# A change to a kernel

A Trainium2 kernel in raw Bass for eight cores. Each change is traced through the code before it is run; then its result is given, and at the end why.

## The inputs

From the reference program:

~~~python
kernel_name = 'mk_prb_d1_jaxref_2048_5a4065'
def setup_inputs(seed: int = 0):
    np.random.seed(seed)
    _w = jnp.asarray
    def _L0_attn_setup():
        import jax, jax.numpy as jnp
        import numpy as np
        NUM_HEADS = 16
        LN_EPS = 1e-05
        def _rope(x):
            S, D = (x.shape[-2], x.shape[-1])
            rot = D // 2
            inv_freq = 1.0 / 10000.0 ** (jnp.arange(0, rot, 2, dtype=jnp.float32) / rot)
            ang = jnp.arange(S, dtype=jnp.float32)[:, None] * inv_freq[None, :]
            ang = jnp.repeat(ang, 2, axis=-1)
            cos, sin = (jnp.cos(ang), jnp.sin(ang))
            xr, xp = (x[..., :rot], x[..., rot:])
            x1, x2 = (xr[..., 0::2], xr[..., 1::2])
            rot_half = jnp.stack((-x2, x1), axis=-1).reshape(xr.shape)
            xr = xr * cos + rot_half * sin
            return jnp.concatenate([xr, xp], axis=-1)
        key = jax.random.key(seed)
        k1, k2, k3 = jax.random.split(key, 3)
        B, S, D = (4, 2048, 2048)
        X = jax.random.normal(k1, (B, S, D), dtype=jnp.float32)
        ln_w = jnp.ones((D,), dtype=jnp.float32)
        ln_b = jnp.zeros((D,), dtype=jnp.float32)
        W_in = jax.random.normal(k2, (D, 3 * D), dtype=jnp.float32) * 0.02
        W_out = jax.random.normal(k3, (D, D), dtype=jnp.float32) * 0.02
        return {'X': X, 'ln_w': ln_w, 'ln_b': ln_b, 'W_in': W_in, 'W_out': W_out}
    _L0_attn_in = _L0_attn_setup()
    def _L0_ffn_setup():
        import jax, jax.numpy as jnp
        import numpy as np
        ZERO_POINT = 128.0
        def _dequant(wq, scale):
            return (wq.astype(jnp.float32) - ZERO_POINT) * scale[:, None]
        key = jax.random.key(seed)
        ks = jax.random.split(key, 7)
        H, I = (2048, 8192)
        B, S = (2, 2048)
        hidden_state = jax.random.normal(ks[0], (B, S, H), dtype=jnp.float32)
        gate_w = jax.random.randint(ks[1], (I, H), 0, 256, dtype=jnp.int32)
        up_w = jax.random.randint(ks[2], (I, H), 0, 256, dtype=jnp.int32)
        down_w = jax.random.randint(ks[3], (H, I), 0, 256, dtype=jnp.int32)
        gate_scale = jax.random.uniform(ks[4], (I,), dtype=jnp.float32) * 0.02
        up_scale = jax.random.uniform(ks[5], (I,), dtype=jnp.float32) * 0.02
        down_scale = jax.random.uniform(ks[6], (H,), dtype=jnp.float32) * 0.02
        return {'hidden_state': hidden_state, 'gate_w': gate_w, 'gate_scale': gate_scale, 'up_w': up_w, 'up_scale': up_scale, 'down_w': down_w, 'down_scale': down_scale}
    _L0_ffn_in = _L0_ffn_setup()
    _d = {
        "L0_attn_X": _L0_attn_in["X"],
        "L0_attn_ln_w": _L0_attn_in["ln_w"],
        "L0_attn_ln_b": _L0_attn_in["ln_b"],
        "L0_attn_W_in": _L0_attn_in["W_in"],
        "L0_attn_W_out": _L0_attn_in["W_out"],
        "L0_ffn_gate_w": _L0_ffn_in["gate_w"],
        "L0_ffn_gate_scale": _L0_ffn_in["gate_scale"],
        "L0_ffn_up_w": _L0_ffn_in["up_w"],
        "L0_ffn_up_scale": _L0_ffn_in["up_scale"],
        "L0_ffn_down_w": _L0_ffn_in["down_w"],
        "L0_ffn_down_scale": _L0_ffn_in["down_scale"],
    }
    _x0 = _d["L0_attn_X"]
    _d["L0_attn_X"] = jax.random.normal(jax.random.fold_in(jax.random.key(seed), 1), (4, 2048, 2048), dtype=_x0.dtype)
    del _x0
    return _d
~~~

## The kernel

This version passes the check below. Parts that the changes do not touch are left out, as marked.

~~~python
import math
from contextlib import ExitStack
import numpy as np
import ml_dtypes
import concourse.bass as bass
import concourse.mybir as mybir
from concourse.bass_utils import run_bass_kernel_spmd
F32 = mybir.dt.float32
BF16 = mybir.dt.bfloat16
AF = mybir.ActivationFunctionType
ALU = mybir.AluOpType
AX = mybir.AxisListType
BF = ml_dtypes.bfloat16
B, S, D, NH, DH, II = 4, 2048, 2048, 16, 128, 8192
ND = D // 128
NT = S // 128
NTO = 8
NI = II // 128
SCALE = 1.0 / math.sqrt(DH)
EPS = 1e-5
INV_D = 1.0 / D
def tiles_of(p):
# ... lines 23 to 32 stand in the diff
PLACE = [{t: i for i, t in enumerate(ts)} for ts in TILES]
TURNS = [[t for t in ts if t[0][1:] == "R"] for ts in TILES]
SQUARES = [("Q", 0, 0), ("Q", 1, 0), ("K", 0, 0), ("K", 1, 0), ("K", 0, 1), ("K", 1, 1)]
SQUARE_STEP = [20, 29, 39, 43, 47, 52]
NORM_STEP = [25, 28, 31, 35, 41, 42, 45, 46, 50, 51, 55, 58]
NORM_TURN = [False] * 4 + [True, False] * 3 + [True, True]
DEN_STEP = [5] * 7 + [7]
def plan_of(p):
    work = []
    for i, (kind, t) in enumerate(TILES[p]):
        work += [(0.5 if kind == "V" else 1.0, ("mm", i, c)) for c in range(ND)]
        if kind[1:] == "P":
# ... lines 45 to 52 left out
PLAN = [None] + [plan_of(p) for p in range(1, 8)]
EARLY = [0, 1, 2, 4, 5, 7]
FILL = [[] for _ in range(64)]
# ... lines 56 to 62 stand in the diff
        d = {}
        def din(name, shape, dtype):
            d[name] = nc.dram_tensor(name, shape, dtype, kind="ExternalInput").ap()
        din("xb", [S, D], F32)
        din("wip", [24, 128, 4096], F32)
# ... lines 68 to 71 left out
        din("cosp", [128, S], F32)
        din("sinp", [128, S], F32)
        din("lnwc", [128, ND], F32)
        din("lnbc", [128, ND], F32)
# ... lines 76 to 78 left out
        din("pmat", [128, 128], BF16)
        din("idf", [128, 128], F32)
        d["out"] = nc.dram_tensor("out", [NTO * 128, D], F32, kind="ExternalOutput").ap()
        d["xns"] = nc.dram_tensor("xns", [128, ND, 1024], BF16, kind="Internal").ap()
        d["ctxs"] = nc.dram_tensor("ctxs", [NH, 128, 1024], BF16, kind="Internal").ap()
        self.d = d
        def at(name, shape, dtype, offset):
            return nc.alloc_sbuf_tensor_at(name, shape, dtype, offset=offset)
# ... lines 87 to 89 left out
        self.ones_bb = at("ones_bb", [128, 128], BF16, c + 512)
        self.n128 = at("n128_r", [1, 512], BF16, c + 768)
        self.hsr = at("hsr", [1, 512], BF16, c + 1792)
        self.rstd = at("rstd_sb", [128, NT], F32, c + 2816)
        self.nmr = at("nmr_sb", [128, NT], F32, c + 2880)
        self.r1p = at("r1p", [128, NT], F32, c + 2944)
        self.eps_c = at("eps_c", [128, 1], F32, c + 3008)
        self.lnw = at("lnw_sb", [128, ND], F32, c + 3072)
        self.lnb = at("lnb_sb", [128, ND], F32, c + 3136)
        self.pm = at("pm_sb", [128, 128], BF16, c + 3200)
        self.idf = at("idf_sb", [128, 128], F32, c + 3456)
        self.ones_f = at("ones_f", [128, 128], F32, c + 3968)
        self.bst = at("bst", [128, 4, 4, 6], F32, c + 4480)
# ... lines 103 to 113 stand in the diff
        self.qm = at("qm", [128, 2], F32, c + 5632)
        self.km = at("km", [128, 2], F32, c + 5664)
        self.biasc = [at(f"biasc{i}", [128, 2], F32, c + 5696 + 32 * i) for i in range(2)]
        a = 22272
        self.xn2 = [at(f"xn2_{k}", [128, ND * 512], BF16, a + 16384 * k) for k in range(4)]
        self.cos = at("cos_sb", [128, S], F32, 87808)
        self.sin = at("sin_sb", [128, S], F32, 96000)
        self.k2 = [at(f"k2_{i}", [128, 2 * S], BF16, 104192 + 8192 * i) for i in range(2)]
        self.q2 = [at(f"q2_{i}", [128, 2 * 1024], BF16, 120576 + 4096 * i) for i in range(2)]
        self.v2 = [at(f"v2_{i}", [128, NT * 256], BF16, 128768 + 8192 * i) for i in range(2)]
        self.wbf = [at(f"wbf{i}", [128, 4096], BF16, 145152 + 8192 * i) for i in range(3)]
        self.wf32 = [at(f"wf32_{i}", [128, 512], F32, 169728 + 2048 * i) for i in range(4)]
# ... lines 126 to 136 left out
        self.xt = [at(f"xt{t}", [128, D], F32, o) for t, o in enumerate(xt_at)]
        self.xnst = [at("xnst0", [128, 8, 512], BF16, 136960), at("xnst1", [128, 8, 512], BF16, 218880)]
        self.bt = [at(f"bt{i}", [128, 128], F32, 202496 + 512 * i) for i in range(4)]
        self.ri = at("ri", [128, 512], F32, 206592)
# ... lines 141 to 146 left out
        self.xnfm = at("xnfm", [128, ND * 1024], BF16, 153344)
# ... lines 148 to 158 left out
        self.pst = b[2:6]
        self.psc = b[2:4]
        self.pcx = b[4:6]
        self.ptu = b[6]
        self.pmi = b[7]
        self.po = b[0:2]
# ... lines 165 to 171 stand in the diff
        self.s_mv = sem("s_mv")
# ... lines 173 to 180 stand in the diff
        self.s_bt = sem("s_bt")
        self.s_bT = sem("s_bT")
# ... lines 183 to 188 stand in the diff
        self.s_wc = sem("s_wc")
        self.s_pj = sem("s_pj")
        self.s_ev = sem("s_ev")
        self.s_tu = sem("s_tu")
        self.s_ta = sem("s_ta")
        self.s_ts = sem("s_ts")
# ... lines 195 to 197 left out
        self.s_nr = sem("s_nr")
# ... lines 199 to 218 left out
        self.s_r1p = sem("s_r1p")
# ... lines 220 to 237 left out
        self.nv = 0
        self.na = 0
    def evicted(self, p, tile):
        return 28 * p + PLACE[p][tile] + 1
    def turned(self, p, tile):
        return 6 * p + TURNS[p].index(tile) + 1
    def sync(self, e):
        d = self.d
        self.load_x(e, 0)
        for i, (name, dst) in enumerate([("lnwc", self.lnw), ("lnbc", self.lnb), ("idf", self.idf)]):
# ... lines 248 to 276 stand in the diff
                self.spill_ctx(e, 2 * g - 1)
            if g < 6:
                self.load_w(e, 3 * (g + 2))
            self.spill_ctx(e, 2 * g)
            if g < 6:
                self.load_w(e, 3 * (g + 2) + 1)
# ... lines 283 to 327 left out
                    self.load_ds(e, tg, fg)
        e.wait_ge(self.s_st, 16 * 32)
    def load_x(self, e, t):
# ... lines 331 to 341 stand in the diff
            e.dma_start(out=self.d["xns"][:, 8 * q:8 * q + 8, k * 512:(k + 1) * 512], in_=self.xnst[q][:, :, :]
                        ).then_inc(self.s_xd[q], 16)
# ... lines 344 to 365 left out
    def tensor(self, e):
        self.first_tensor(e)
        self.attn_tensor(e)
        self.out_tensor(e)
# ... lines 370 to 414 stand in the diff
        if c == 0 and n >= 2:
            e.wait_ge(self.s_ev, n - 1)
        if kind == "V":
            m = e.matmul(self.pj[n % 2][:, 0:256],
                         self.xn2[t // 4][:, c * 512 + (t % 4) * 128:c * 512 + (t % 4) * 128 + 128],
                         self.wbf[2][:, c * 256:c * 256 + 256], start=(c == 0), stop=(c == ND - 1))
        else:
            half = 128 if kind[1] == "P" else 0
            m = e.matmul(self.pj[n % 2][:, :],
                         self.wbf[0 if kind[0] == "Q" else 1][:, c * 256 + half:c * 256 + half + 128],
                         self.xn2[t][:, c * 512:c * 512 + 512], start=(c == 0), stop=(c == ND - 1))
        if c == ND - 1:
            m.then_inc(self.s_pj, 1)
    def turn_tensor(self, e, p, r):
        n = 6 * p + r
        e.wait_ge(self.s_ev, self.evicted(p, TURNS[p][r]))
        if p == 0 and r == 0:
            e.wait_ge(self.s_const[3], 16)
        if n:
            e.wait_ge(self.s_ts, n)
        if p and r == 0:
            e.wait_ge(self.s_nr, 12 * p)
        e.matmul(self.ptu[:, :], self.pm[:, :], self.rraw[n % 2][:, :], start=True, stop=True
                 ).then_inc(self.s_tu, 1)
# ... lines 439 to 445 stand in the diff
        elif NORM_TURN[j]:
            if j == 4:
                e.wait_ge(self.s_ts, 6 * p + 6)
            else:
                e.wait_ge(self.s_nr, 12 * p + (j if j == 11 else j - 1))
        elif j in (0, 5):
            e.wait_ge(self.s_rc, 4 * (p - 1) + (1 if j == 0 else 2))
        else:
            e.wait_ge(self.s_nr, 12 * p + (j if j < 4 else j - 1))
# ... lines 455 to 461 stand in the diff
            hh, qg, kb = s // 32, s // 16 % 2, s % 16
            if s == 0:
                e.wait_ge(self.s_ro, 6 * g + 6)
                e.wait_ge(self.s_ev, max(self.evicted(g, ("QP", 1)), self.evicted(g, ("KP", 3))))
# ... lines 466 to 472 stand in the diff
            if g < 7:
                p = g + 1
                for what in PLAN[p][s]:
                    if what[0] == "mm":
                        i, c = what[1:]
                        if c == 0 and TILES[p][i] == ("QR", 0):
                            e.wait_ge(self.s_wc, 24 * p + 8)
                        if c == 0 and TILES[p][i] == ("KR", 0):
                            e.wait_ge(self.s_wc, 24 * p + 16)
                        if c == 0 and TILES[p][i] == ("V", 0):
                            e.wait_ge(self.s_wc, 24 * p + 24)
                        self.proj_tensor(e, p, i, c)
                    elif what[0] == "turn":
                        self.turn_tensor(e, p, what[1])
                    else:
                        self.norm_tensor(e, p, what[1])
# ... lines 489 to 497 left out
    def context_tensor(self, e, m):
# ... lines 499 to 501 left out
        if m % 64 < 16:
            e.wait_ge(self.s_ev, self.evicted(g, ("V", kb)))
# ... lines 504 to 507 left out
    def den_tensor(self, e, u):
# ... lines 509 to 512 left out
        if u == 0:
            e.wait_ge(self.s_nr, 12)
        elif p < 8 and u % 4 in (1, 2):
            e.wait_ge(self.s_nr, 12 * p + (4 if u % 4 == 1 else 10))
# ... lines 517 to 531 left out
    def out_tensor(self, e):
# ... lines 533 to 544 left out
        for i in range(2, 32):
# ... lines 546 to 553 left out
            first = 14 if i < 8 else 0
# ... lines 555 to 562 left out
    def ffn_tensor(self, e):
        e.wait_ge(self.s_poe, 26)
        for tg in range(2):
            for ic in range(NI):
                isc, i2, sl = ic // 2, ic % 2, ic % 2
                n, par = tg * NI + ic, isc % 2
                for gate in (True, False):
# ... lines 570 to 577 left out
                    dst = self.pg[sl] if gate else self.pu[sl]
# ... lines 579 to 587 left out
            for fg in range(4):
                for pc in range(4):
# ... lines 590 to 596 left out
                    for tb in range(4):
# ... lines 598 to 606 left out
                        if pc == 3:
                            e.matmul(self.pd[tb][:, :], self.hsr[0:1, tb * 128:(tb + 1) * 128],
                                     self.n128[0:1, :], start=False, stop=True).then_inc(self.s_dt, 1)
    def hsum_tensor(self, e, tg, ic):
# ... lines 611 to 613 left out
        e.matmul(self.phs[:, :], self.ones_bb[:, :], self.hfm[:, ic * 512:(ic + 1) * 512],
                 start=(ic == 0), stop=(ic == NI - 1)).then_inc(self.s_hs, 1)
    def vmark(self, inst):
# ... lines 617 to 676 stand in the diff
            n = 16 * k + c
            if k and c % 8 == 0:
                e.wait_ge(self.s_xd[c // 8], 16)
            e.wait_ge(self.s_te, n + 1)
            e.tensor_mul(self.xnst[c // 8][:, c % 8, :], self.pst[n % 4][:, :], self.ri[:, :]
                         ).then_inc(self.s_tn, 1)
    def turn_vector(self, e, p, r):
        kind, t = TURNS[p][r]
        n = 6 * p + r
# ... lines 686 to 693 stand in the diff
        e.wait_ge(self.s_ts, n + 1)
        for h in range(2):
            m = e.tensor_add(dst[64 * h:64 * h + 64, h * size + t * 512:h * size + t * 512 + 512],
                             self.ra[n % 2][64 * h:64 * h + 64, :], self.rs[64 * h:64 * h + 64, :])
        m.then_inc(self.s_ro, 1)
    def norm_vector(self, e, p, j):
        kind, h, half = SQUARES[j // 2]
        o = (0 if kind == "Q" else 2 + 2 * half) + j % 2
        e.wait_ge(self.s_nm, 12 * p + j + 1)
        e.reduce_max(self.mx[:, h, o:o + 1], self.nbank(p, j)[:, :], axis=AX.X).then_inc(self.s_nr, 1)
    def bound_vector(self, e, p):
        e.wait_ge(self.s_nr, 12 * p + 12)
        self.vmark(e.reduce_max(self.qm[:, :], self.mx[:, :, 0:2], axis=AX.X))
        self.vmark(e.reduce_max(self.km[:, :], self.mx[:, :, 2:6], axis=AX.X))
        e.wait_ge(self.s_vself, self.nv)
        self.vmark(e.tensor_add(self.qm[:, :], self.qm[:, :], self.km[:, :]))
        e.wait_ge(self.s_vself, self.nv)
        if p >= 2:
            e.wait_ge(self.s_ex, 64 * (p - 1))
        e.tensor_scalar(self.biasc[p % 2][:, :], self.qm[:, :], -0.5 * SCALE, None, ALU.mult).then_inc(self.s_bi, 1)
# ... lines 714 to 738 left out
    def sum_vector(self, e, u, part):
# ... lines 740 to 750 left out
        if part == 2:
            e.wait_ge(self.s_sm, 3 * u + 3)
            self.vmark(e.tensor_add(t[:, 0:1024], t[:, 0:1024], t[:, 1024:2048]))
            e.wait_ge(self.s_vself, self.nv)
# ... lines 755 to 757 left out
    def scale_vector(self, e, u):
# ... lines 759 to 762 left out
        e.reciprocal(self.rb[:, :], self.pmi[:, :]).then_inc(self.s_rc, 1)
        e.wait_ge(self.s_rc, u + 1)
        e.wait_ge(self.s_av, 16 * u + 16)
        if g < 7:
            if g >= 2:
                e.wait_ge(self.s_cd[h % 2], 16 * (g - 1))
            dst, o = self.ctx[g % 2], h % 2 * 1024 + qg * 512
        else:
# ... lines 771 to 777 stand in the diff
                e.wait_ge(self.s_dt, 16 * tg)
            e.tensor_copy(self.hsr[:, :], self.phs[0:1, :]).then_inc(self.s_he, 1)
            for fg in range(4):
# ... lines 781 to 791 left out
                for t4 in range(4):
# ... lines 793 to 796 left out
                    if n == 0:
                        e.wait_ge(self.s_r1p, 1)
                    else:
                        e.wait_ge(self.s_ad, n)
                    e.tensor_scalar(self.sst[:, :], self.xst[:, :], self.r1p[:, t:t + 1], self.nmr[:, t:t + 1],
                                    ALU.mult, ALU.add).then_inc(self.s_ax, 1)
# ... lines 803 to 805 left out
    def amark(self, inst):
        inst.then_inc(self.s_aself, 1)
        self.na += 1
    def scalar(self, e):
        self.first_scalar(e)
        self.attn_scalar(e)
# ... lines 812 to 858 stand in the diff
        src = self.pj[n % 2]
        e.wait_ge(self.s_pj, n + 1)
        if kind == "V":
            if p >= 2:
                e.wait_ge(self.s_av, 64 * (p - 1))
            e.activation(self.v2[p % 2][:, t * 256:(t + 1) * 256], src[:, 0:256], AF.Copy).then_inc(self.s_ev, 1)
        elif kind[1] == "R":
            r = 6 * p + TURNS[p].index((kind, t))
            if r >= 2:
                e.wait_ge(self.s_tu, r - 1)
                e.wait_ge(self.s_ta, r - 1)
            e.activation(self.rraw[r % 2][:, :], src[:, :], AF.Copy).then_inc(self.s_ev, 1)
        else:
            dst, size = (self.q2[p % 2], 1024) if kind[0] == "Q" else (self.k2[p % 2], 2048)
            e.activation(dst[0:64, size + t * 512:size + t * 512 + 512], src[0:64, :], AF.Copy)
            e.activation(dst[64:128, t * 512:t * 512 + 512], src[64:128, :], AF.Copy).then_inc(self.s_ev, 1)
    def square_scalar(self, e, p, j):
        kind, h, half = SQUARES[j]
        if 6 * p + j:
            e.wait_ge(self.s_nm, 12 * p + 2 * j)
        e.wait_ge(self.s_ro, self.turned(p, (kind + "R", 2 * half + 1)))
        e.wait_ge(self.s_ev, self.evicted(p, (kind + "P", 2 * half + 1)))
        if kind == "Q":
            src = self.q2[p % 2][:, h * 1024:(h + 1) * 1024]
        else:
            src = self.k2[p % 2][:, h * 2048 + half * 1024:h * 2048 + half * 1024 + 1024]
        e.activation(self.sqb[:, :], src, AF.Square).then_inc(self.s_sq, 1)
    def attn_scalar(self, e):
        for n in range(64 * 8):
# ... lines 888 to 896 left out
            e.activation(self.ebig[:, kb * 512:kb * 512 + 512], self.psc[n % 2][:, :], AF.Exp,
                         bias=self.biasc[g % 2][:, hh:hh + 1], scale=SCALE).then_inc(self.s_ex, 1)
# ... lines 899 to 916 left out
    def ffn_scalar(self, e):
        d = self.d
        for tg in range(2):
            for ic in range(NI):
# ... lines 921 to 924 left out
                elif tg == 0:
                    e.wait_ge(self.s_woc, 64)
                elif tg:
                    e.wait_ge(self.s_ga, 16 * tg)
                e.activation(self.sgp[:, :], self.pg[sl][:, :], AF.Silu, scale=self.gsc[:, ic:ic + 1]
                             ).then_inc(self.s_sg, 1)
                e.wait_ge(self.s_u, n + 1)
                e.activation(self.sup[:, :], self.pu[sl][:, :], AF.Identity, scale=self.usc[:, ic:ic + 1]
                             ).then_inc(self.s_su, 1)
            for fg in range(4):
                for t4 in range(4):
# ... lines 936 to 939 left out
                                ).then_inc(self.s_xs, 16)
                    e.wait_ge(self.s_ad, n + 1)
# ... lines 942 to 959 stand in the diff
            p = g + 1
            for s in range(64):
                for what in PLAN[p][s]:
                    if what[0] == "turn":
                        self.turn_pool(e, p, what[1])
# ... lines 965 to 1001 left out
    def cast_part(self, e, j, q):
        p, w, n = j // 3, j % 3, 8 * j + q
        e.wait_ge(self.s_wl[n % 4], 16 * (n // 4 + 1))
# ... lines 1005 to 1021 stand in the diff
                     ).then_inc(self.s_ta, 1)
def build_program():
# ... lines 1024 to 1033 left out
def host_prep(inputs):
# ... lines 1035 to 1045 left out
    wip = np.empty((24, 128, 4096), np.float32)
# ... lines 1047 to 1066 left out
    shared = dict(
        wip=wip, wop=wop, gbp=gbp, ubp=ubp, dwp=dwp,
# ... lines 1069 to 1073 left out
        idf=np.eye(128, dtype=np.float32),
    )
    pm = np.zeros((128, 128), np.float32)
# ... lines 1077 to 1083 left out
    for c in range(8):
# ... lines 1085 to 1090 left out
        cos, sin = np.cos(ang2).T.astype(np.float32), np.sin(ang2).T.astype(np.float32)
# ... lines 1092 to 1106 left out
~~~

## The check

Each version is built for the chip and then run in the instruction-level simulator with its race detector on. The run must end, and the outputs must be finite and agree with the reference within bounds. A version can fail by a data race, a semaphore race, a deadlock, NaN or inf, wrong values, a read of memory that it has not written, or a refusal by the build. The simulator fills memory that was never written with NaN and refuses most reads of bytes that still belong to an earlier tile.

## Change 1, to the kernel above

~~~diff
--- before.py
+++ after.py
@@ -23,10 +23,8 @@
     if p:
         return ([(k + x, t) for k, n in (("Q", 2), ("K", 4)) for t in range(n) for x in "RP"]
                 + [("V", t) for t in range(16)])
-    out = []
-    for t in range(4):
-        if t < 2:
-            out += [("QR", t), ("QP", t)]
+    out = [(k + x, t) for k in "QK" for t in range(2) for x in "RP"] + [("V", t) for t in range(8)]
+    for t in (2, 3):
         out += [("KR", t), ("KP", t)] + [("V", 4 * t + i) for i in range(4)]
     return out
 TILES = [tiles_of(p) for p in range(8)]
@@ -56,7 +54,7 @@
 for _i in range(len(EARLY) * 14):
     FILL[24 + _i * 40 // (len(EARLY) * 14)].append((_i // 14, _i % 14))
 LATE = [8, 9] + EARLY + [3, 6] + list(range(10, 32))
-BATCHES = [[0], [1], [2], [3], [4, 5, 6, 7], [8, 9, 10, 11], [12, 13, 14, 15]]
+BATCHES = [(0, 1), (1, 2), (2, 3), (3, 4), (4, 6), (6, 8), (8, 10), (10, 12), (12, 14), (14, 16)]
 class Program:
     def __init__(self, nc, st):
         self.nc = nc
@@ -103,11 +101,10 @@
         self.mv = at("mv", [128, NT, 2], F32, c + 4864)
         self.lnv = at("lnv", [128, NT], F32, c + 4992)
         self.xst = at("xst0", [128, 512], F32, c + 3072)
-        self.rsq = at("rsq", [128, NT], F32, c + 5120)
-        self.v1 = at("v1", [128, NT], F32, c + 5184)
-        self.ln2 = at("ln2", [128, NT], F32, c + 5248)
-        self.r2 = at("r2", [128, NT], F32, c + 5312)
-        self.ir2 = at("ir2", [128, NT], F32, c + 5376)
+        self.sqa = at("sqa", [128, NTO], F32, c + 5120)
+        self.ln2 = at("ln2", [128, NTO], F32, c + 5248)
+        self.ngm = at("ngm", [128, NT], F32, c + 5312)
+        self.eps2_c = at("eps2_c", [128, 1], F32, c + 5376)
         self.sc = at("sc", [128, NT], F32, c + 5440)
         self.nm = at("nm", [128, NT], F32, c + 5504)
         self.mx = at("mx", [128, 2, 6], F32, c + 5568)
@@ -165,7 +162,8 @@
         self.pg, self.pu, self.pd = b[0:2], b[2:4], b[0:4]
         self.phs, self.sst = b[4], b[6]
         sem = lambda name: st.enter_context(nc.semaphore(name))
-        self.s_const = [sem(f"s_const{i}") for i in range(8)]
+        self.s_const = [sem(f"s_const{i}") for i in range(6)]
+        self.s_cs = [sem(f"s_cs{i}") for i in range(4)]
         self.s_vconst = sem("s_vconst")
         self.s_ldx = [sem(f"s_ldx{i}") for i in range(16)]
         self.s_bs = sem("s_bs")
@@ -173,8 +171,7 @@
         self.s_aself = sem("s_aself")
         self.s_vself = sem("s_vself")
         self.s_rs = sem("s_rs")
-        self.s_v1 = sem("s_v1")
-        self.s_r2 = sem("s_r2")
+        self.s_ng = sem("s_ng")
         self.s_sc = sem("s_sc")
         self.s_xha = sem("s_xha")
         self.s_xhp = sem("s_xhp")
@@ -183,6 +180,7 @@
         self.s_ri = sem("s_ri")
         self.s_tr = sem("s_tr")
         self.s_te = sem("s_te")
+        self.s_td = sem("s_td")
         self.s_tn = sem("s_tn")
         self.s_xd = [sem(f"s_xd{i}") for i in range(2)]
         self.s_wl = [sem(f"s_wl{i}") for i in range(4)]
@@ -248,29 +246,36 @@
             e.dma_start(out=dst[:, :], in_=d[name][:, :]).then_inc(self.s_const[i], 16)
         for t in (1, 2, 3):
             self.load_x(e, t)
-        self.load_w(e, 0)
-        for i, (name, dst) in enumerate([("pmat", self.pm), ("cosp", self.cos), ("sinp", self.sin)]):
-            e.dma_start(out=dst[:, :], in_=d[name][:, :]).then_inc(self.s_const[3 + i], 16)
+        self.load_turns(e, 0)
+        e.dma_start(out=self.pm[:, :], in_=d["pmat"][:, :]).then_inc(self.s_const[3], 16)
+        for q in range(4):
+            self.load_wpart(e, q)
+        self.load_x(e, 4)
+        for q in range(4, 8):
+            self.load_wpart(e, q)
+        for t in (5, 6, 7):
+            self.load_x(e, t)
+        self.spill_x(e, 0)
         self.load_w(e, 1)
-        for t in (4, 5, 6, 7):
-            self.load_x(e, t)
         self.load_w(e, 2)
-        e.wait_ge(self.s_tr, 16)
+        self.load_turns(e, 1)
         for t in (8, 9):
             self.load_x(e, t)
-        self.spill_x(e, 0)
         e.wait_ge(self.s_tr, 32)
-        for t in (10, 11, 12, 13):
+        for t in (10, 11):
             self.load_x(e, t)
         self.spill_x(e, 1)
-        e.wait_ge(self.s_xd[0], 32)
-        self.load_x(e, 14)
-        e.wait_ge(self.s_xd[1], 32)
-        self.load_x(e, 15)
+        for t in (12, 13):
+            self.load_x(e, t)
+        self.load_turns(e, 2)
+        for q in range(2):
+            e.wait_ge(self.s_xd[q], 32)
+            self.load_x(e, 14 + q)
+        self.load_turns(e, 3)
         self.load_w(e, 3)
         self.load_w(e, 4)
         for i, (name, dst) in enumerate([("gscp", self.gsc), ("uscp", self.usc)]):
-            e.dma_start(out=dst[:, :], in_=d[name][:, :]).then_inc(self.s_const[6 + i], 16)
+            e.dma_start(out=dst[:, :], in_=d[name][:, :]).then_inc(self.s_const[4 + i], 16)
         for g in range(7):
             self.load_w(e, 3 * (g + 1) + 2)
             if g:
@@ -331,11 +336,16 @@
         e.dma_start(out=self.xt[t][:, :], in_=self.d["xb"][t * 128:(t + 1) * 128, :]).then_inc(self.s_ldx[t], 16)
     def load_w(self, e, j):
         for q in range(8):
-            n = 8 * j + q
-            if n >= 4:
-                e.wait_ge(self.s_wc, n - 3)
-            e.dma_start(out=self.wf32[n % 4][:, :], in_=self.d["wip"][j, :, q * 512:(q + 1) * 512]
-                        ).then_inc(self.s_wl[n % 4], 16)
+            self.load_wpart(e, 8 * j + q)
+    def load_wpart(self, e, n):
+        if n >= 4:
+            e.wait_ge(self.s_wc, n - 3)
+        e.dma_start(out=self.wf32[n % 4][:, :], in_=self.d["wip"][n // 8, :, n % 8 * 512:(n % 8 + 1) * 512]
+                    ).then_inc(self.s_wl[n % 4], 16)
+    def load_turns(self, e, t):
+        for name, dst in (("cosp", self.cos), ("sinp", self.sin)):
+            e.dma_start(out=dst[:, t * 512:(t + 1) * 512], in_=self.d[name][:, t * 512:(t + 1) * 512]
+                        ).then_inc(self.s_cs[t], 16)
     def spill_x(self, e, k):
         for q in range(2):
             e.wait_ge(self.s_tn, 16 * k + 8 * q + 8)
@@ -370,45 +380,90 @@
         self.ffn_tensor(e)
     def first_tensor(self, e):
         e.wait_ge(self.s_const[2], 16)
-        e.wait_ge(self.s_vconst, 4)
-        for k in range(4):
-            if k < 2:
-                e.wait_ge(self.s_bt, 4 * k + 4)
-                if k:
-                    e.wait_ge(self.s_ri, k)
-                for i in range(4):
-                    m = e.transpose(self.pmi[:, i * 128:(i + 1) * 128], self.bt[i][:, :], self.idf[:, :])
-                m.then_inc(self.s_bT, 1)
-            if k == 0:
-                e.wait_ge(self.s_xha, 4)
-            else:
-                e.wait_ge(self.s_xhp, 4 * k)
+        e.wait_ge(self.s_vconst, 5)
+        self.chunks_tensor(e, 0, range(4))
+        self.bt_tensor(e, 0)
+        self.chunks_tensor(e, 0, range(4, ND))
+        self.ready_tensor(e, 0)
+        e.wait_ge(self.s_wc, 8)
+        self.pair_tensor(e, "Q", 0)
+        self.chunks_tensor(e, 1, range(4))
+        self.bt_tensor(e, 1)
+        self.chunks_tensor(e, 1, range(4, ND))
+        self.ready_tensor(e, 1)
+        self.pair_tensor(e, "Q", 1)
+        e.wait_ge(self.s_wc, 16)
+        self.pair_tensor(e, "K", 0)
+        self.pair_tensor(e, "K", 1)
+        e.wait_ge(self.s_wc, 24)
+        self.values_tensor(e, 0)
+        self.norm_tensor(e, 0, 0)
+        self.values_tensor(e, 1)
+        self.norm_tensor(e, 0, 1)
+        self.values_tensor(e, 2)
+        self.values_tensor(e, 3)
+        self.norm_tensor(e, 0, 2)
+        for c in range(ND):
+            self.chunks_tensor(e, 2, (c,))
+            self.values_tensor(e, 4 + c // 4, c % 4)
+            if c in (3, 11, 15):
+                self.norm_tensor(e, 0, {3: 3, 11: 4, 15: 5}[c])
+        self.ready_tensor(e, 2)
+        self.pair_tensor(e, "K", 2)
+        self.norm_tensor(e, 0, 6)
+        for c in range(ND):
+            self.chunks_tensor(e, 3, (c,))
+            self.values_tensor(e, 8 + c // 4, c % 4)
+            if c == 3:
+                self.norm_tensor(e, 0, 7)
+        self.ready_tensor(e, 3)
+        self.pair_tensor(e, "K", 3)
+        self.values_tensor(e, 12)
+        self.values_tensor(e, 13)
+        self.norm_tensor(e, 0, 8)
+        self.norm_tensor(e, 0, 9)
+        self.values_tensor(e, 14)
+        self.norm_tensor(e, 0, 10)
+        self.norm_tensor(e, 0, 11)
+        self.values_tensor(e, 15)
+    def bt_tensor(self, e, k):
+        e.wait_ge(self.s_bt, 4 * k + 4)
+        if k:
+            e.wait_ge(self.s_ri, k)
+        for i in range(4):
+            m = e.transpose(self.pmi[:, i * 128:(i + 1) * 128], self.bt[i][:, :], self.idf[:, :])
+        m.then_inc(self.s_bT, 1)
+    def chunks_tensor(self, e, k, cs):
+        if cs[0] == 0:
+            e.wait_ge(self.s_xha, 4 + 2 * k)
+            e.wait_ge(self.s_xhp, 1 + 2 * k)
+        for c in cs:
+            n = 16 * k + c
+            if n >= 4:
+                b = n - 4
+                if b < 32:
+                    e.wait_ge(self.s_te, b + 1)
+                    e.wait_ge(self.s_tn, b + 1)
+                elif b % 2 == 0:
+                    e.wait_ge(self.s_te, 32 + (b - 32) // 2 + 1)
+                else:
+                    e.wait_ge(self.s_td, (b - 32) // 2 + 1)
+            for i in range(4):
+                m = e.transpose(self.pst[n % 4][:, i * 128:(i + 1) * 128],
+                                self.xt[4 * k + i][:, c * 128:(c + 1) * 128], self.idf[:, :])
+            m.then_inc(self.s_tr, 1)
+    def ready_tensor(self, e, k):
+        e.wait_ge(self.s_te, 16 * (k + 1) if k < 2 else 32 + 8 * (k - 1))
+        if k >= 2:
+            e.wait_ge(self.s_td, 8 * (k - 1))
+    def pair_tensor(self, e, kind, t):
+        for x in "RP":
             for c in range(ND):
-                n = 16 * k + c
-                if n >= 4:
-                    e.wait_ge(self.s_te, n - 3)
-                    if n - 4 < 32:
-                        e.wait_ge(self.s_tn, n - 3)
-                for i in range(4):
-                    m = e.transpose(self.pst[n % 4][:, i * 128:(i + 1) * 128],
-                                    self.xt[4 * k + i][:, c * 128:(c + 1) * 128], self.idf[:, :])
-                m.then_inc(self.s_tr, 1)
-            for i, (kind, t) in enumerate(TILES[0]):
-                if (t // 4 if kind == "V" else t) != k:
-                    continue
-                if i in (0, 2, 4):
-                    e.wait_ge(self.s_wc, 4 * i + 8)
-                if i == 0 or (kind, t) in (("QR", 1), ("KR", 2), ("KR", 3)):
-                    e.wait_ge(self.s_te, 16 * k + 16)
-                for c in range(ND):
-                    self.proj_tensor(e, 0, i, c)
-                if kind[1:] == "P":
-                    self.turn_tensor(e, 0, TURNS[0].index((kind[0] + "R", t)))
-                if kind == "V" and t in (8, 9, 10, 11):
-                    for j in (2 * (t - 8), 2 * (t - 8) + 1):
-                        self.norm_tensor(e, 0, j)
-        for j in range(8, 12):
-            self.norm_tensor(e, 0, j)
+                self.proj_tensor(e, 0, PLACE[0][kind + x, t], c)
+        self.turn_tensor(e, 0, TURNS[0].index((kind + "R", t)))
+    def values_tensor(self, e, t, quarter=None):
+        for c in range(ND) if quarter is None else range(4 * quarter, 4 * quarter + 4):
+            self.proj_tensor(e, 0, PLACE[0]["V", t], c)
     def proj_tensor(self, e, p, i, c):
         kind, t = TILES[p][i]
         n = 28 * p + i
@@ -439,7 +494,11 @@
     def norm_tensor(self, e, p, j):
         e.wait_ge(self.s_sq, 6 * p + j // 2 + 1)
         if p == 0:
-            if j:
+            if j in (9, 11):
+                e.wait_ge(self.s_ts, 6)
+            if j >= 9:
+                e.wait_ge(self.s_nr, j - 1)
+            elif j:
                 e.wait_ge(self.s_nr, j)
             else:
                 e.wait_ge(self.s_ri, 2)
@@ -455,7 +514,7 @@
         e.matmul(self.nbank(p, j)[:, :], self.ones_bb[:, :], self.sqb[:, (j % 2) * 512:(j % 2) * 512 + 512],
                  start=True, stop=True).then_inc(self.s_nm, 1)
     def nbank(self, p, j):
-        return self.ptu if p and NORM_TURN[j] else self.pmi
+        return self.ptu if (NORM_TURN[j] if p else j in (9, 11)) else self.pmi
     def attn_tensor(self, e):
         for n in range(64 * 8):
             g, s = n // 64, n % 64
@@ -466,7 +525,7 @@
             if n >= 2:
                 e.wait_ge(self.s_ex, n - 1)
             else:
-                e.wait_ge(self.s_te, 64)
+                self.ready_tensor(e, 3)
             e.matmul(self.psc[n % 2][:, :], self.k2[g % 2][:, hh * 2048 + kb * 128:hh * 2048 + (kb + 1) * 128],
                      self.q2[g % 2][:, hh * 1024 + qg * 512:hh * 1024 + qg * 512 + 512],
                      start=True, stop=True).then_inc(self.s_ms, 1)
@@ -617,60 +676,80 @@
         inst.then_inc(self.s_vself, 1)
         self.nv += 1
     def vector(self, e):
-        for dst, val in ((self.ones_bb, 1.0), (self.ones_f, 1.0), (self.n128, -128.0), (self.eps_c, EPS)):
+        for dst, val in ((self.ones_bb, 1.0), (self.ones_f, 1.0), (self.n128, -128.0), (self.eps_c, EPS),
+                         (self.eps2_c, EPS * EPS)):
             e.memset(dst[:, :], val).then_inc(self.s_vconst, 1)
         self.first_vector(e)
         self.attn_vector(e)
         self.ffn_vector(e)
     def first_vector(self, e):
-        e.wait_ge(self.s_vconst, 4)
-        for b in range(4):
-            self.stats_vector(e, b)
+        e.wait_ge(self.s_vconst, 5)
+        for t in range(4):
+            self.stats_vector(e, t)
+        self.bt_vector(e, 0)
         self.rows_vector(e, 0)
+        self.stats_vector(e, 4)
+        self.stats_vector(e, 5)
         self.turn_vector(e, 0, 0)
-        self.stats_vector(e, 4)
+        self.stats_vector(e, 6)
+        self.stats_vector(e, 7)
+        self.bt_vector(e, 1)
+        self.rows_vector(e, 1)
         self.turn_vector(e, 0, 1)
-        self.rows_vector(e, 1)
+        self.stats_vector(e, 8)
         self.turn_vector(e, 0, 2)
-        self.stats_vector(e, 5)
+        self.stats_vector(e, 9)
         self.turn_vector(e, 0, 3)
+        self.norm_vector(e, 0, 0)
+        self.stats_vector(e, 10)
+        self.norm_vector(e, 0, 1)
+        self.stats_vector(e, 11)
+        self.norm_vector(e, 0, 2)
+        e.wait_ge(self.s_const[0], 16)
+        e.wait_ge(self.s_const[1], 16)
+        self.odd_vector(e, 2, (1, 3))
+        self.norm_vector(e, 0, 3)
+        self.odd_vector(e, 2, (5, 7, 9, 11))
+        self.norm_vector(e, 0, 4)
+        self.stats_vector(e, 12)
+        self.odd_vector(e, 2, (13, 15))
+        self.norm_vector(e, 0, 5)
+        self.stats_vector(e, 13)
         self.turn_vector(e, 0, 4)
-        self.stats_vector(e, 6)
-        for j in range(8):
-            self.norm_vector(e, 0, j)
+        self.norm_vector(e, 0, 6)
+        self.stats_vector(e, 14)
+        self.stats_vector(e, 15)
+        self.odd_vector(e, 3, (1, 3))
+        self.norm_vector(e, 0, 7)
+        self.odd_vector(e, 3, (5, 7, 9, 11, 13, 15))
         self.turn_vector(e, 0, 5)
         for j in range(8, 12):
             self.norm_vector(e, 0, j)
         self.bound_vector(e, 0)
-    def stats_vector(self, e, b):
-        ts = BATCHES[b]
-        lo, hi = ts[0], ts[-1] + 1
-        for t in ts:
-            e.wait_ge(self.s_ldx[t], 16)
-            if t >= 4:
-                e.wait_ge(self.s_mv, t - 3)
-            for q in range(4):
-                m = e.bn_stats(self.bst[:, t % 4, q, :], self.xt[t][:, q * 512:(q + 1) * 512])
-            m.then_inc(self.s_bs, 1)
-            e.wait_ge(self.s_bs, t + 1)
-            e.bn_aggr(self.mv[:, t, :], self.bst[:, t % 4, :, :]).then_inc(self.s_mv, 1)
-        e.wait_ge(self.s_rs, b + 1)
-        self.vmark(e.tensor_mul(self.rsq[:, lo:hi], self.rstd[:, lo:hi], self.rstd[:, lo:hi]))
-        e.wait_ge(self.s_vself, self.nv)
-        e.tensor_mul(self.v1[:, lo:hi], self.rsq[:, lo:hi], self.mv[:, lo:hi, 1]).then_inc(self.s_v1, 1)
-        e.wait_ge(self.s_r2, b + 1)
-        self.vmark(e.tensor_mul(self.sc[:, lo:hi], self.rstd[:, lo:hi], self.r2[:, lo:hi]))
-        e.scalar_tensor_tensor(self.nmr[:, lo:hi], self.mv[:, lo:hi, 0], -1.0, self.rstd[:, lo:hi],
-                               ALU.mult, ALU.mult)
-        e.wait_ge(self.s_vself, self.nv)
-        e.scalar_tensor_tensor(self.nm[:, lo:hi], self.mv[:, lo:hi, 0], -1.0, self.sc[:, lo:hi],
-                               ALU.mult, ALU.mult).then_inc(self.s_sc, 1)
-        for t in ts:
-            if t < NTO:
-                if t >= 4:
-                    e.wait_ge(self.s_bT, 1)
-                e.tensor_scalar(self.bt[t % 4][:, :], self.ones_f[:, :], self.ir2[:, t:t + 1], None, ALU.mult
-                                ).then_inc(self.s_bt, 1)
+    def stats_vector(self, e, t):
+        e.wait_ge(self.s_ldx[t], 16)
+        if t >= 4:
+            e.wait_ge(self.s_mv, t - 3)
+        for q in range(4):
+            m = e.bn_stats(self.bst[:, t % 4, q, :], self.xt[t][:, q * 512:(q + 1) * 512])
+        m.then_inc(self.s_bs, 1)
+        e.wait_ge(self.s_bs, t + 1)
+        e.bn_aggr(self.mv[:, t, :], self.bst[:, t % 4, :, :]).then_inc(self.s_mv, 1)
+        e.wait_ge(self.s_mv, t + 1)
+        e.tensor_scalar(self.ngm[:, t:t + 1], self.mv[:, t, 0:1], -1.0, None, ALU.mult).then_inc(self.s_ng, 1)
+    def bt_vector(self, e, k):
+        e.wait_ge(self.s_rs, k + 1)
+        if k:
+            e.wait_ge(self.s_bT, k)
+        for t in range(4 * k, 4 * k + 4):
+            e.tensor_scalar(self.bt[t % 4][:, :], self.ones_f[:, :], self.rstd[:, t:t + 1], self.sqa[:, t:t + 1],
+                            ALU.mult, ALU.mult).then_inc(self.s_bt, 1)
+    def odd_vector(self, e, k, cs):
+        for c in cs:
+            n = 16 * k + c
+            e.wait_ge(self.s_tr, n + 1)
+            e.tensor_scalar(self.xn2[k][:, c * 512:(c + 1) * 512], self.pst[n % 4][:, :], self.lnw[:, c:c + 1],
+                            self.lnb[:, c:c + 1], ALU.mult, ALU.add).then_inc(self.s_td, 1)
     def rows_vector(self, e, k):
         e.wait_ge(self.s_ri, k + 1)
         for c in range(ND):
@@ -686,8 +765,8 @@
         e.wait_ge(self.s_tu, n + 1)
         if n:
             e.wait_ge(self.s_ro, n)
-        else:
-            e.wait_ge(self.s_const[5], 16)
+        if p == 0:
+            e.wait_ge(self.s_cs[t], 32)
         e.tensor_mul(self.rs[:, :], self.ptu[:, :], self.sin[:, t * 512:(t + 1) * 512]).then_inc(self.s_ts, 1)
         dst, size = (self.q2[p % 2], 1024) if kind[0] == "Q" else (self.k2[p % 2], 2048)
         e.wait_ge(self.s_ta, n + 1)
@@ -771,7 +850,8 @@
             dst, o = self.ctxf, h * 1024 + qg * 512
         e.tensor_mul(dst[:, o:o + 512], self.pcx[u % 2][:, :], self.rb[:, :]).then_inc(self.s_cx, 1)
     def ffn_vector(self, e):
-        e.tensor_scalar(self.r1p[:, :], self.rstd[:, :], 1.0, None, ALU.add).then_inc(self.s_r1p, 1)
+        e.tensor_scalar(self.r1p[:, 0:NTO], self.rstd[:, 0:NTO], 1.0, None, ALU.add)
+        e.tensor_mul(self.nmr[:, 0:NTO], self.ngm[:, 0:NTO], self.rstd[:, 0:NTO]).then_inc(self.s_r1p, 1)
         for tg in range(2):
             e.wait_ge(self.s_hs, tg * NI + NI)
             if tg:
@@ -812,47 +892,101 @@
         self.out_scalar(e)
         self.ffn_scalar(e)
     def first_scalar(self, e):
-        e.wait_ge(self.s_vconst, 4)
-        for b in range(4):
-            self.stats_scalar(e, b)
-            e.wait_ge(self.s_sc, b + 1)
-            e.activation(self.xt[b][:, :], self.xt[b][:, :], AF.Identity, bias=self.nm[:, b:b + 1],
-                         scale=self.sc[:, b:b + 1]).then_inc(self.s_xha, 1)
+        e.wait_ge(self.s_vconst, 5)
+        for t in range(4):
+            self.scale_scalar(e, t)
+            self.row_scalar(e, t, 2048 if t < 3 else 1024)
+        self.dev_scalar(e, 0)
         e.wait_ge(self.s_const[0], 16)
         e.wait_ge(self.s_const[1], 16)
-        for k in range(4):
-            if k < 2:
-                e.wait_ge(self.s_bT, k + 1)
-                if k:
-                    e.wait_ge(self.s_tn, 16 * k)
-                e.activation(self.ri[:, :], self.pmi[:, :], AF.Copy).then_inc(self.s_ri, 1)
-            for c in range(ND):
-                n = 16 * k + c
-                e.wait_ge(self.s_tr, n + 1)
-                e.activation(self.xn2[k][:, c * 512:(c + 1) * 512], self.pst[n % 4][:, :], AF.Identity,
-                             bias=self.lnb[:, c:c + 1], scale=self.lnw[:, c:c + 1]).then_inc(self.s_te, 1)
-            for i, (kind, t) in enumerate(TILES[0]):
-                if (t // 4 if kind == "V" else t) != k:
-                    continue
-                self.evict_scalar(e, 0, i)
-                if kind == "KP" and k < 3:
-                    self.stats_scalar(e, 4 + k)
-                if kind == "V" and t in (7, 8, 9, 10):
-                    self.square_scalar(e, 0, t - 7)
+        self.chunks_scalar(e, 0, range(4))
+        self.ri_scalar(e, 0)
+        self.chunks_scalar(e, 0, range(4, ND))
+        self.made_scalar(e, "QR", 0)
+        self.made_scalar(e, "QP", 0)
+        self.scale_scalar(e, 4)
+        self.row_scalar(e, 4, 2048)
+        self.scale_scalar(e, 5)
+        self.row_scalar(e, 6, 2048)
+        self.dev_scalar(e, 1)
+        self.chunks_scalar(e, 1, range(4))
+        self.ri_scalar(e, 1)
+        self.chunks_scalar(e, 1, range(4, ND))
+        self.made_scalar(e, "QR", 1)
+        self.made_scalar(e, "QP", 1)
+        self.made_scalar(e, "KR", 0)
+        self.made_scalar(e, "KP", 0)
+        self.scale_scalar(e, 6)
+        self.row_scalar(e, 8, 2048)
+        self.made_scalar(e, "KR", 1)
+        self.made_scalar(e, "KP", 1)
+        self.square_scalar(e, 0, 0)
+        self.made_scalar(e, "V", 0)
+        self.made_scalar(e, "V", 1)
+        self.scale_scalar(e, 7)
+        self.row_scalar(e, 10, 2048)
+        self.made_scalar(e, "V", 2)
+        self.square_scalar(e, 0, 1)
+        self.made_scalar(e, "V", 3)
+        self.chunks_scalar(e, 2, (0, 2))
+        self.made_scalar(e, "V", 4)
+        self.chunks_scalar(e, 2, (4, 6))
+        self.made_scalar(e, "V", 5)
+        self.square_scalar(e, 0, 2)
+        self.chunks_scalar(e, 2, (8, 10))
+        self.made_scalar(e, "V", 6)
+        self.chunks_scalar(e, 2, (12, 14))
+        self.made_scalar(e, "V", 7)
+        self.square_scalar(e, 0, 3)
+        self.scale_scalar(e, 8)
+        self.row_scalar(e, 12, 2048)
+        self.made_scalar(e, "KR", 2)
+        self.made_scalar(e, "KP", 2)
+        self.scale_scalar(e, 9)
+        self.row_scalar(e, 14, 2048)
+        for q in range(4):
+            self.chunks_scalar(e, 3, (4 * q, 4 * q + 2))
+            self.made_scalar(e, "V", 8 + q)
+        self.made_scalar(e, "KR", 3)
+        self.made_scalar(e, "KP", 3)
         self.square_scalar(e, 0, 4)
+        self.made_scalar(e, "V", 12)
+        self.made_scalar(e, "V", 13)
         self.square_scalar(e, 0, 5)
-    def stats_scalar(self, e, b):
-        ts = BATCHES[b]
-        lo, hi = ts[0], ts[-1] + 1
+        self.made_scalar(e, "V", 14)
+        self.made_scalar(e, "V", 15)
+    def scale_scalar(self, e, b):
+        lo, hi = BATCHES[b]
         e.wait_ge(self.s_mv, hi)
-        self.amark(e.activation(self.lnv[:, lo:hi], self.mv[:, lo:hi, 1], AF.Ln, bias=self.eps_c[:, :]))
+        self.amark(e.activation(self.lnv[:, lo:hi], self.mv[:, lo:hi, 1], AF.Ln, bias=self.eps2_c[:, :], scale=1.0 + EPS))
         e.wait_ge(self.s_aself, self.na)
-        e.activation(self.rstd[:, lo:hi], self.lnv[:, lo:hi], AF.Exp, scale=-0.5).then_inc(self.s_rs, 1)
-        e.wait_ge(self.s_v1, b + 1)
-        self.amark(e.activation(self.ln2[:, lo:hi], self.v1[:, lo:hi], AF.Ln, bias=self.eps_c[:, :]))
+        e.activation(self.sc[:, lo:hi], self.lnv[:, lo:hi], AF.Exp, scale=-0.5).then_inc(self.s_sc, 1)
+    def row_scalar(self, e, t, size):
+        e.wait_ge(self.s_sc, t + 1 if t < 4 else 3 + t // 2)
+        e.wait_ge(self.s_ng, t + 1)
+        self.amark(e.activation(self.nm[:, t:t + 1], self.sc[:, t:t + 1], AF.Identity, scale=self.ngm[:, t:t + 1]))
         e.wait_ge(self.s_aself, self.na)
-        e.activation(self.ir2[:, lo:hi], self.ln2[:, lo:hi], AF.Exp, scale=0.5)
-        e.activation(self.r2[:, lo:hi], self.ln2[:, lo:hi], AF.Exp, scale=-0.5).then_inc(self.s_r2, 1)
+        e.activation(self.xt[t][:, 0:size], self.xt[t][:, 0:size], AF.Identity, bias=self.nm[:, t:t + 1],
+                     scale=self.sc[:, t:t + 1]).then_inc(self.s_xha, 1)
+    def dev_scalar(self, e, k):
+        lo, hi = 4 * k, 4 * k + 4
+        self.amark(e.activation(self.ln2[:, lo:hi], self.mv[:, lo:hi, 1], AF.Ln, bias=self.eps_c[:, :]))
+        e.activation(self.sqa[:, lo:hi], self.lnv[:, lo:hi], AF.Exp, scale=0.5)
+        e.wait_ge(self.s_aself, self.na)
+        e.activation(self.rstd[:, lo:hi], self.ln2[:, lo:hi], AF.Exp, scale=-0.5).then_inc(self.s_rs, 1)
+    def ri_scalar(self, e, k):
+        e.wait_ge(self.s_bT, k + 1)
+        if k:
+            e.wait_ge(self.s_tn, 16 * k)
+        e.activation(self.ri[:, :], self.pmi[:, :], AF.Copy).then_inc(self.s_ri, 1)
+    def chunks_scalar(self, e, k, cs):
+        for c in cs:
+            n = 16 * k + c
+            e.wait_ge(self.s_tr, n + 1)
+            e.activation(self.xn2[k][:, c * 512:(c + 1) * 512], self.pst[n % 4][:, :], AF.Identity,
+                         bias=self.lnb[:, c:c + 1], scale=self.lnw[:, c:c + 1]).then_inc(self.s_te, 1)
+    def made_scalar(self, e, kind, t):
+        self.evict_scalar(e, 0, PLACE[0][kind, t])
     def evict_scalar(self, e, p, i):
         kind, t = TILES[p][i]
         n = 28 * p + i
@@ -942,18 +1076,22 @@
                     e.dma_start(out=d["out"][t * 128:(t + 1) * 128, fg * 512:(fg + 1) * 512],
                                 in_=self.acc[:, t * D + fg * 512:t * D + fg * 512 + 512]).then_inc(self.s_st, 16)
     def gpsimd(self, e):
+        self.row_pool(e, 3, 1024)
         self.cast_pool(e, 0)
+        self.row_pool(e, 5, 0)
+        self.turn_pool(e, 0, 0)
+        self.row_pool(e, 7, 0)
         self.cast_pool(e, 1)
-        self.turn_pool(e, 0, 0)
-        self.rows_pool(e, 1)
         self.cast_pool(e, 2)
         self.turn_pool(e, 0, 1)
         self.turn_pool(e, 0, 2)
+        self.row_pool(e, 9, 0)
         self.turn_pool(e, 0, 3)
-        self.rows_pool(e, 2)
+        self.row_pool(e, 11, 0)
+        self.row_pool(e, 13, 0)
+        self.turn_pool(e, 0, 4)
+        self.row_pool(e, 15, 0)
         self.cast_pool(e, 3)
-        self.turn_pool(e, 0, 4)
-        self.rows_pool(e, 3)
         self.turn_pool(e, 0, 5)
         self.cast_pool(e, 4)
         for g in range(7):
@@ -1005,17 +1143,17 @@
         if q == 0 and p:
             e.wait_ge(self.s_pj, self.evicted(p - 1, (("QP", 1), ("KP", 3), ("V", 15))[w]))
         e.tensor_copy(self.wbf[w][:, q * 512:(q + 1) * 512], self.wf32[n % 4][:, :]).then_inc(self.s_wc, 1)
-    def rows_pool(self, e, k):
-        e.wait_ge(self.s_sc, 4 + k)
-        for t in range(4 * k, 4 * k + 4):
-            e.tensor_scalar(self.xt[t][:, :], self.xt[t][:, :], self.sc[:, t:t + 1], self.nm[:, t:t + 1],
-                            ALU.mult, ALU.add).then_inc(self.s_xhp, 1)
+    def row_pool(self, e, t, first):
+        e.wait_ge(self.s_sc, t + 1 if t < 4 else 3 + t // 2)
+        e.wait_ge(self.s_ng, t + 1)
+        e.tensor_scalar(self.xt[t][:, first:], self.xt[t][:, first:], self.ngm[:, t:t + 1], self.sc[:, t:t + 1],
+                        ALU.add, ALU.mult).then_inc(self.s_xhp, 1)
     def turn_pool(self, e, p, r):
         kind, t = TURNS[p][r]
         n = 6 * p + r
         e.wait_ge(self.s_ev, self.evicted(p, (kind, t)))
-        if n == 0:
-            e.wait_ge(self.s_const[4], 16)
+        if p == 0:
+            e.wait_ge(self.s_cs[t], 32)
         if n >= 2:
             e.wait_ge(self.s_ro, n - 1)
         e.tensor_mul(self.ra[n % 2][:, :], self.rraw[n % 2][:, :], self.cos[:, t * 512:(t + 1) * 512]
~~~

### Trace

1. Hunks in order.
 - TILES[0] is reordered; BATCHES becomes ten ranges.
 - Small tiles: rsq, v1, r2, ir2 go; sqa, ngm, eps2_c come.
 - Semaphores: s_const 8 to 6, s_cs[4], s_ng, s_td come; s_v1, s_r2 go.
 - sync: cos/sin in four pieces, weights in parts, spill_x(0) earlier.
 - first_tensor, first_vector, first_scalar and gpsimd are rewritten. Odd chunks of groups 2 and 3 are evicted by Vector (s_td).
 - Norms 9 and 11 of p=0 use ptu. The attn start uses ready_tensor(3). r1p and nmr are built in ffn_vector.

2. Tile order. TILES[0] = QR0 QP0 QR1 QP1 KR0 KP0 KR1 KP1 V0-7 KR2 KP2 V8-11 KR3 KP3 V12-15, 28 entries. The `made_scalar` calls and the pair/values calls follow exactly that order, so s_pj and s_ev match `PLACE`. TURNS[0] is now QR0 QR1 KR0 KR1 KR2 KR3, the order of turns on three engines. Cast 3 waits s_pj 4 (QP1) and cast 4 waits 24 (KP3), both after the last reader of the weights.

3. Bytes. sqa c+5120..5152, ln2 c+5248..5280, ngm c+5312..5376, eps2_c c+5376..5380, sc from 5440. Does xst (c+3072, 2048 bytes, ends at c+5120) overwrite ngm before nmr is formed? It ends below sqa; ngm and rstd (c+2816) survive.

4. Values. Old: v1 = rstd²·var, sc = rstd/sqrt(v1+eps) = 1/sqrt(var(1+eps)+eps²). New `scale=1.0 + EPS`, bias eps², exponent -0.5: the same. Old rows were multiplied by ir2, giving (x-m)·rstd; new `rstd * sqa` with sqa = 1/sc gives the same. Scalar applies sc·x - m·sc; Pool applies (x-m)·sc. nmr = -m·rstd, as before. rstd exists only for rows 0-7, and the printed uses take 0:NTO.

5. Same-engine hazards. lnv, ln2 and nm are read after `wait_ge(self.s_aself, self.na)`; sc after s_sc; mv in ngm after s_mv t+1. sqa carries no increment, but rstd follows it on ScalarE, which the Trainium skill's PSUM page gives as strict FIFO, and s_rs fires on completion of the later one. r1p before nmr on VectorE is the same case.

6. Row counts. Scalar rows: 0-3, 4, 6, 8, 10, 12, 14; Pool rows: 3 (upper half), 5, 7, ..., 15. Waits 4+2k and 1+2k: k=0 4/1, k=1 6/3, k=2 8/5, k=3 10/7. Row t≥4 waits s_sc 3+t//2: row 5 waits 5 (batch (4,6)), row 15 waits 10 (last batch). Row 3 splits 0:1024 and 1024:, disjoint. In-place writes follow s_mv, hence bn_stats.

7. PSUM recycling. pst[n%4]: n=36 reuses chunk 32, te 33; n=37 reuses 33, td 1; n=39 td 2; n=48 reuses 44, te 39; n=49 reuses 45, td 7; n=63 reuses 59, td 14. Before group 2, te = tn = 32. Even chunks add 16 more: te 48; td 16. `ready_tensor(e, 3)` waits exactly 48 and 16, so psc on b[2:4] is free, with pcx behind it. The old te 64 would never arrive, and its printed wait is replaced. Vector's odd writes to xn2 are disjoint columns; lnw/lnb are awaited first.

8. Deadlock, first part. Tensor: chunks 0-3, bt0, chunk 4 needs te 1 and tn 1. Scalar does four chunks then ri; Vector's rows0 needs ri 1: runs. chunks1 needs xha 6: row 6 needs mv 8, behind turn 0 on Vector; that needs tu 1 and ta 1. Pool reaches turn 0 after row 5, which needs mv 6, from stats 4 and 5 placed before turn 0. Closed. bt1 waits s_rs 2, made before Scalar's chunks1; bt slots wait s_bT 1; ri waits tn 16.

9. Deadlock, middle. Scalar's batch (8,10) needs stats 9, behind turn 2; turn 2 needs KR0's eviction, already issued, and Pool turn 2, before row 9. Batch (10,12) needs stats 11, behind norm 1; tensor norm 1 follows V1 (n=9, needs ev 8=KP1), and KP1 is before it on Scalar. Group 2, c=5 needs td 1 from (1,3) after norm 2, whose square 1 follows V2. c=9 needs td 3, after norm_vector 3, issued by tensor at c=3. Norm 4 at c=11 needs sq 3, after V5; Vector's (5,7,9,11) needs tr 44, before that norm. Square 3 needs nm 6, at c=15. No cycle.

10. Deadlock, end. Batch (12,14) needs stats 13, after norm 5. Turn 4 needs KR2 evicted, after row 12; Pool row 13 precedes it with sc 9. Stats 14 and 15 load after xd 32, both from spill_x(1), which needs tn 32. Group 3: norm 7 at c=3 needs sq 4, nr 7. Square 4 needs ro 6; turn 5 needs Pool turn 5 behind cast 3, whose weights load after load_turns(3). V13 needs ev 24; norms 8-11 follow.

11. Norm banks. Norm 9 to ptu waits ts 6, last read of ptu. Norm 10 on pmi waits nr 9 = norm 8 read; norm 11 waits nr 10 = norm 9 read. Square 5 waits nm 10 before overwriting sqb. p=1's first turn waits nr 12.

12. Loads. Each s_cs[t] gets two DMAs and is waited at the full 32, satisfying the DMA page's warning about partial counts. Removed `wait_ge(self.s_tr, 16)`: is xt 8 loaded over live rows? spill_x(0) waits tn 16, behind te 16, behind tr 16; closed. Loads 10-13 keep tr 32; 14 and 15 keep xd 32. Weight part n waits wc n-3; parts 20-23 need only Pool's casts.

13. s_const shrinks to six and gscp/uscp take indices 4 and 5. No wait on these two is printed; xt_at is left out and is not shown to disagree.

14. The riskiest new access is the transpose into a bank evicted by alternating engines, closed by the b%2 waits on s_te and s_td. All traced orders finish. The forecast is a pass, with residual risk in the left-out lines.

Verdict before the run: it passes the check (chance of passing: 80 in 100).

### Result

The version passed the check. It also gave the right result on a Trainium2 chip.

## Why change 1 passed

A near version deadlocked:

~~~text
DeadlockException: Deadlock detected!
simulate(): machine quiescent with 5 timeline(s) still parked — deadlock:
  Core 0: DVE waits for PL, PL waits for ACT, ACT waits for DVE.
  Core 0: DVE is stuck at I-15718 (EventSemaphore, just before kernel.py:775): s_ta (Sem153) is 4 and must be >= 5. PL I-20893 (TensorTensor, kernel.py:1159) would add 1, but comes 6 instructions after I-20887, where PL is stuck; 43 more instructions would add to it.
  Core 0: PL is stuck at I-20887 (EventSemaphore, just before kernel.py:1149): s_sc (Sem133) is 9 and must be >= 10. ACT I-17518 (Activation, kernel.py:963) would add 1, but comes 3 instructions after I-17515, where ACT is stuck.
[cut]
~~~

From that version to this one:

~~~diff
--- before.py
+++ after.py
@@ -1090,6 +1090,6 @@
         self.row_pool(e, 11, 0)
         self.row_pool(e, 13, 0)
+        self.turn_pool(e, 0, 4)
         self.row_pool(e, 15, 0)
-        self.turn_pool(e, 0, 4)
         self.cast_pool(e, 3)
         self.turn_pool(e, 0, 5)
~~~

The fragile place is the Pool order `self.turn_pool(e, 0, 4)` before `self.row_pool(e, 15, 0)`. Row 15 waits for s_sc 3 + 15 // 2 = 10, which `scale_scalar(e, 9)` gives only after s_mv 16. Vector reaches `stats_vector` for 14 and 15 only after `turn_vector(e, 0, 4)`, which waits for s_ta 5, and Pool's turn 4 gives that.

With the two lines swapped, the near version closed the ring. Its message says that DVE is stuck with s_ta at 4, needing 5, and that PL is stuck with s_sc at 9, needing 10. ACT waits for DVE; the cut message does not print that semaphore, likely s_mv for batch (14, 16).

In the passing order, Pool's turn 4 needs only KR2 evicted, s_cs[2] at 32 and s_ro 3. KR2 is evicted before Scalar's scale 9. Row 13, still ahead of turn 4, needs s_sc 9; its batch (12, 14) needs stats 13, which Vector issues before turn 4. So nothing ahead of Pool's turn 4 depends on it.

The deciding rule comes from the code and the message: an engine parked at a wait issues nothing later on its queue, so a producer must not sit behind a wait that depends on it.

The trace in hindsight. The forecast was right. Steps 8 to 10 decided it by walking the queues. Step 10 holds "Pool row 13 precedes it with sc 9", but it never says that row 15 needs s_sc 10, that this lies behind stats 15 and Vector's turn 4, and that Pool's turn 4 therefore has to come before row 15. The one order that the near version broke was thus not closed explicitly, and "All traced orders finish" in step 14 covers less than the whole ring. Step 13 left the renumbered s_const and, on left-out lines, the xt_at offsets open; step 12's safety of the early loads leans on those offsets too. The passing run reports no fault in either.

To carry over. When hand-ordered work is interleaved over several engine queues, take each wait on a batched statistic, find the last producer in its chain, and check that nothing this chain needs stands behind that wait on the waiting engine's queue.
